# A change to a kernel

A Trainium2 kernel in raw Bass. Each change is traced through the code before it is run; then its result is given, and at the end why.

## The inputs

From the reference program:

~~~python
kernel_name = 'mk_gnn_ffn_d4_gnn_r32_64c004'
~~~

The reference program's inputs, by name, type and shape:

~~~text
x: float32 [3125, 256]
src: int32 [50000]
dst: int32 [50000]
edge_attr_4: float32 [50000, 4]
edge_attr_8: float32 [50000, 8]
L0_gnn_W: float32 [256, 256]
L0_gnn_a: float32 [512]
L0_ffn_router_w: float32 [32, 256]
L0_ffn_router_b: float32 [32]
L0_ffn_W1: float32 [32, 256, 64]
L0_ffn_b1: float32 [32, 64]
L0_ffn_W2: float32 [32, 64, 256]
L0_ffn_b2: float32 [32, 256]
L1_gnn_w1_s: float32 [64, 64]
L1_gnn_w1_v: float32 [64, 64]
L1_gnn_wsc_s: float32 [64, 64]
L1_gnn_wsc_v: float32 [64, 64]
L1_gnn_w2_s: float32 [128, 64]
L1_gnn_w2_v: float32 [128, 64]
L1_gnn_fc_w1: float32 [8, 64]
L1_gnn_fc_w2: float32 [64, 64]
L1_gnn_fc_w3: float32 [64, 256]
L1_gnn_g_s: float32 [64]
L1_gnn_g_v: float32 [64]
L1_ffn_router_w1: float32 [256, 128]
L1_ffn_router_b1: float32 [128]
L1_ffn_router_w2: float32 [128, 6]
L1_ffn_router_b2: float32 [6]
L1_ffn_expert_w1: float32 [6, 256, 256]
L1_ffn_expert_b1: float32 [6, 256]
L1_ffn_expert_w2: float32 [6, 256, 256]
L1_ffn_expert_b2: float32 [6, 256]
L1_ffn_expert_w3: float32 [6, 256, 256]
L1_ffn_expert_b3: float32 [6, 256]
L2_gnn_Wq: float32 [256, 256]
L2_gnn_bq: float32 [256]
L2_gnn_Wk: float32 [256, 256]
L2_gnn_bk: float32 [256]
L2_gnn_Wv: float32 [256, 256]
L2_gnn_bv: float32 [256]
L2_gnn_Wo: float32 [256, 256]
L2_gnn_bo: float32 [256]
L2_gnn_W1: float32 [256, 512]
L2_gnn_b1: float32 [512]
L2_gnn_W2: float32 [512, 256]
L2_gnn_b2: float32 [256]
L2_gnn_g1: float32 [256]
L2_gnn_be1: float32 [256]
L2_gnn_g2: float32 [256]
L2_gnn_be2: float32 [256]
L2_ffn_Wr: float32 [256, 8]
L2_ffn_br: float32 [8]
L2_ffn_W1: float32 [8, 256, 256]
L2_ffn_b1: float32 [8, 256]
L2_ffn_g1: float32 [8, 256]
L2_ffn_be1: float32 [8, 256]
L2_ffn_m1: float32 [8, 256]
L2_ffn_v1: float32 [8, 256]
L2_ffn_W2: float32 [8, 256, 256]
L2_ffn_b2: float32 [8, 256]
L2_ffn_g2: float32 [8, 256]
L2_ffn_be2: float32 [8, 256]
L2_ffn_m2: float32 [8, 256]
L2_ffn_v2: float32 [8, 256]
L2_ffn_Wo: float32 [8, 256, 256]
L2_ffn_bo: float32 [8, 256]
L3_gnn_W: float32 [4, 256, 64]
L3_gnn_att: float32 [4, 128]
L3_ffn_router_w: float32 [8, 256]
L3_ffn_w1: float32 [8, 256, 256]
L3_ffn_b1: float32 [8, 256]
L3_ffn_w2: float32 [8, 256, 256]
L3_ffn_b2: float32 [8, 256]
~~~

## The kernel

This version passes the check below. Parts that the changes do not touch are left out, as marked.

~~~python
from collections import namedtuple
from contextlib import ExitStack
import concourse.bass as bass
from concourse import mybir
FP = mybir.dt.float32
BF = mybir.dt.bfloat16
F16 = mybir.dt.float16
I32 = mybir.dt.int32
U32 = mybir.dt.uint32
ALU = mybir.AluOpType
ACT = mybir.ActivationFunctionType
AX = mybir.AxisListType
NN = 3125
NE = 50000
D = 256
NT = 25
NP_ = NT * 128
# ... lines 18 to 23 left out
NSLOT = 58
# ... lines 25 to 32 left out
        self.sem, self.base, self.n, self.step = sem, base, n, step
    def at(self, i):
        return self.sem, self.base + (i + 1) * self.step
# ... lines 36 to 38 left out
class Ring:
    def __init__(self, marks):
        self.marks = marks
    def sem(self, i):
        return self.marks[i % len(self.marks)].sem
    def at(self, i):
        return self.marks[i % len(self.marks)].at(i // len(self.marks))
    @property
    def ends(self):
# ... lines 48 to 50 left out
        self.sem, self.n = sem, 0
    def up(self):
        self.n += 1
        return self.sem
    def now(self):
        return self.sem, self.n
def due(i, lag, n):
    return [i - lag] if 0 <= i - lag < n else []
def build(nc, A, out, stop=8):
    ctx = ExitStack()
    with ctx:
# ... lines 62 to 74 left out
        P, V, S, Q = [Own(ctx.enter_context(nc.semaphore(f"own_{n}"))) for n in ("pe", "dve", "act", "pool")]
        X = sb("X", [128, NT, D])
        XNT = sb("XNT", [128, 2, NP_])
# ... lines 78 to 126 left out
        PB = [ctx.enter_context(nc.psum_tensor(f"PB{i}", [128, 512], FP)) for i in range(8)]
# ... lines 128 to 134 left out
        OUTS = dram("OUTS", [NSLOT * 128, 256])
# ... lines 136 to 185 left out
            def pe(e):
                e.wait_ge(*consts.last)
            def act(e):
                e.wait_ge(*consts.last)
# ... lines 190 to 192 left out
        def rank(T, n, E, table, ntt, bits, pos=None, scratch=None):
# ... lines 194 to 201 left out
            W = region([128, n])
# ... lines 203 to 264 left out
            def pe(e):
                e.wait_ge(*key_counts.last)
                e.matmul(PB[0][:, 0:E], tri[:, :], cnt, start=True, stop=True)
                e.matmul(PB[1][:, 0:E], ones[:, :], cnt, start=True, stop=True).then_inc(key_totals.sem, 1)
# ... lines 269 to 322 left out
            def act(self, e):
                e.wait_ge(*self.moments.last)
                e.activation(rstd[:, :], mv[:, :, 1], ACT.Sqrt, bias=eps[:, 0:1], scale=1.0).then_inc(self.deviations.sem, 1)
        def normal(e, dst, src, t):
            return e.tensor_scalar(dst, src[:, t, :], mv[:, t, 0:1], rstd[:, t:t + 1], ALU.subtract, ALU.mult)
        class Turns:
# ... lines 329 to 340 left out
            def pe_tile(self, e, t):
                e.wait_ge(*self.rows.at(t))
                if t >= 2:
                    e.wait_ge(*self.xnt.at(t - 2))
                e.transpose(PB[t % 2][:, 0:128], self.xn[:, t % self.nb, 0:128], ident[:, :])
                e.transpose(PB[t % 2][:, 128:256], self.xn[:, t % self.nb, 128:256],
                            ident[:, :]).then_inc(self.turned.sem, 1)
            def pe(self, e):
                for t in range(NT):
                    self.pe_tile(e, t)
            def act(self, e, t):
                e.wait_ge(*self.turned.at(t))
                e.activation(XNT[:, :, t * 128:(t + 1) * 128], PB[t % 2][:, 0:256].rearrange("p (k n) -> p k n", k=2),
                             ACT.Copy).then_inc(self.xnt.sem, 1)
            def act_affine(self, e, t, gc, bc):
                e.wait_ge(*self.turned.at(t))
                e.activation(XNT[:, 0, t * 128:(t + 1) * 128], PB[t % 2][:, 0:128], ACT.Identity,
                             bias=bc[:, 0:1], scale=gc[:, 0:1])
                e.activation(XNT[:, 1, t * 128:(t + 1) * 128], PB[t % 2][:, 128:256], ACT.Identity,
                             bias=bc[:, 1:2], scale=gc[:, 1:2]).then_inc(self.xnt.sem, 1)
        def halves_of(src):
            return src.rearrange("(k p) n -> p k n", p=128)
        class Sort:
# ... lines 364 to 524 left out
            def act_move(self, e, c):
# ... lines 526 to 532 left out
                for k in range(2):
                    m = e.activation(self.L[:, c % self.RB, k, :], self.lanes[:, b % 2, j, :], ACT.Copy,
                                     scale=self.N2[:, c, k:k + 1])
# ... lines 536 to 620 left out
        def l0_gnn():
            K, O = [region([128, EC], I32) for _ in range(2)]
# ... lines 623 to 731 left out
            def act_project(e):
                norm.act(e)
                for i in range(NT + 1):
                    for t in due(i, 0, NT):
                        turns.act(e, t)
                    for t in due(i, 1, NT):
# ... lines 738 to 741 left out
                        e.activation(hb[:, t % 4, 0:257], PB[2 + t % 2][:, 0:257], ACT.Copy).then_inc(h_kept.sem, 1)
                    for c in moves(i):
                        sort_s.act_move(e, c)
            def dve_project(e):
# ... lines 746 to 750 left out
                for i in range(NT + 1):
                    for t in due(i, 0, NT):
                        turns.dve_free(e, t)
                        normal(e, xn[:, t % 4, :], X, t).then_inc(turns.rows.sem, 1)
# ... lines 755 to 758 left out
            GB, OB, TB, EB = 6, 9, 3, 4
# ... lines 760 to 787 left out
            def pool_edges(e):
                e.wait_ge(*sort_s.records.last)
                e.wait_ge(*zeroed.last)
                for end in tab_out.ends:
                    e.wait_ge(*end)
# ... lines 793 to 867 left out
            def act_edges(e):
                e.wait_ge(*cleared.last)
                for i in range(SG + 10):
                    for g in due(i, 8, SG):
# ... lines 872 to 875 left out
                        for j in range(G):
                            m = e.activation(msg[:, g % 2, j, 0:258], Gt[:, g % GB, j, :], ACT.Copy,
                                             scale=ev[:, g % EB, j:j + 1])
                            if j % 2:
                                m.then_inc(weighed.sem, 1)
                    for g in due(i, 7, SG):
                        e.wait_ge(*leaked.at(g))
                        e.activation(ev[:, g % EB, :], lr[:, g % EB, :], ACT.Exp, scale=-1.0).then_inc(weight.sem, 1)
                    for g in due(i, 3, SG):
# ... lines 885 to 887 left out
                        e.activation(OHT[:, g % TB, :], PB[g % 2][:, :], ACT.Copy).then_inc(oht_kept.sem, 1)
                    act_dst(e, i)
                e.wait_ge(*rowsums.last)
                for t in range(NT):
                    e.activation(ACC[:, t, 0:256], ACC[:, t, 0:256], ACT.Relu, scale=rs[:, t:t + 1]).then_inc(scaled.sem, 1)
            def dve_edges(e):
                e.wait_ge(*zeroed.last)
                for end in tab_out.ends:
                    e.wait_ge(*end)
# ... lines 897 to 926 left out
                for t in range(NT):
                    e.wait_ge(*scaled.at(t))
                    e.tensor_tensor(X[:, t, :], X[:, t, :], ACC[:, t, 0:256], ALU.add).then_inc(x_done.sem, 1)
                    e.wait_ge(*x_done.at(t))
                    tile_stats(e, t)
            def add(e, g):
                tiles = tiles_of(e, "dve_pair", TTS, g)
                for h in range(2):
# ... lines 935 to 937 left out
                    e.tensor_tensor(ACC[:, bass.ds(tiles[h], 1), :], ACC[:, bass.ds(tiles[h], 1), :],
                                    PB[3 + h][:, 0:259].unsqueeze(1), ALU.add).then_inc(added.sem, 1)
            def pe(e):
                pe_sort(e)
                pe_project(e)
                pe_edges(e)
# ... lines 944 to 947 left out
            def act(e):
                act_project(e)
                act_edges(e)
# ... lines 951 to 957 left out
        class LinearRouter:
            def __init__(self, weight, bias, E):
                self.E, self.weight, self.bias = E, weight, bias
                self.spare = None
                self.w = region([128, 2, E])
                self.b = None if bias is None else region([128, E])
                self.weights = marks("router_in", 1 if bias is None else 2, 16)
                per = 512 // E
                self.spans = [(t, min(NT, t + per)) for t in range(0, NT, per)]
                self.scored = marks("scored", len(self.spans))
                self.scores = marks("scores", 1)
            def sp(self, e):
                e.dma_start(self.w, halves_of(self.weight)).then_inc(self.weights.sem, 16)
# ... lines 971 to 987 stand in the diff
                for q, (t0, t1) in enumerate(self.spans):
                    e.wait_ge(*self.scored.at(q))
                    pv = PB[2 + q][:, 0:(t1 - t0) * E].rearrange("p (t e) -> p t e", e=E)
                    if self.b is None:
                        m = e.tensor_copy(lgt[:, t0:t1, 0:E], pv)
                    else:
                        m = e.tensor_tensor(lgt[:, t0:t1, 0:E], pv,
                                            self.b.unsqueeze(1).to_broadcast([128, t1 - t0, E]), ALU.add)
                m.then_inc(self.scores.sem, 1)
                e.wait_ge(*self.scores.last)
        class HiddenRouter:
            def __init__(self):
                self.w1 = region([128, 2, 128])
                self.b1 = region([128, 1])
                self.w2 = region([128, 6])
                self.b2 = region([128, 6])
                self.rh = region([128, NP_])
                self.spare = self.rh
                self.weights = marks("router_in", 4, 16)
                self.hidden = marks("up", 7)
                self.hidden_kept = marks("up_kept", 7)
                self.scored = marks("scored", 1)
                self.scores = marks("scores", 1)
            def sp(self, e):
                e.dma_start(self.w1, halves_of(A["L1_ffn_router_w1"])).then_inc(self.weights.sem, 16)
                e.dma_start(self.b1, A["L1_ffn_router_b1"].rearrange("(p a) -> p a", a=1)).then_inc(self.weights.sem, 16)
# ... lines 1014 to 1040 stand in the diff
                e.tensor_tensor(lgt[:, :, 0:6], PB[4][:, 0:150].rearrange("p (t e) -> p t e", e=6),
                                self.b2.unsqueeze(1).to_broadcast([128, NT, 6]), ALU.add).then_inc(self.scores.sem, 1)
                e.wait_ge(*self.scores.last)
        class Softmax:
# ... lines 1045 to 1050 left out
            def dve(self, e, lgt):
                mx, E = self.mx, self.E
                e.tensor_reduce(mx, lgt, axis=AX.X, op=ALU.max).then_inc(V.up(), 1)
                e.wait_ge(*V.now())
                e.tensor_tensor(lgt, lgt, mx.unsqueeze(2).to_broadcast([128, NT, 8]), ALU.subtract).then_inc(self.shifted.sem, 1)
                e.wait_ge(*self.exps.last)
                e.tensor_reduce(mx, lgt, axis=AX.X, op=ALU.add).then_inc(V.up(), 1)
# ... lines 1058 to 1060 left out
                m = e.tensor_tensor(lgt, lgt, mx.unsqueeze(2).to_broadcast([128, NT, 8]), ALU.mult)
# ... lines 1062 to 1067 left out
            def act(self, e, lgt):
                e.wait_ge(*self.shifted.last)
                e.activation(lgt, lgt, ACT.Exp).then_inc(self.exps.sem, 1)
# ... lines 1071 to 1082 left out
            def act(self, e, lgt, rw):
                pass
# ... lines 1085 to 1102 left out
            def act(self, e, lgt, rw):
                self.softmax.act(e, lgt)
                e.wait_ge(*self.apart.last)
                e.activation(rw[:, 1, :], self.d, ACT.Exp).then_inc(self.second.sem, 1)
        class TwoByShare:
# ... lines 1108 to 1110 left out
            def dve(self, e, lgt, top, ix, rw):
# ... lines 1112 to 1120 left out
                e.tensor_tensor(rw, top[:, :, 0:2].rearrange("p t k -> p k t"),
                                d.unsqueeze(1).to_broadcast([128, 2, NT]), ALU.mult).then_inc(V.up(), 1)
                e.wait_ge(*V.now())
            def act(self, e, lgt, rw):
                self.softmax.act(e, lgt)
        def routed(begun, E, K, NS, dims, W, B, columns, func, router, choose, keep=False, fine=None, last=False):
            EP = max(E, 8)
            direct = K == 2
            xs = region([128, NT, D])
# ... lines 1130 to 1143 left out
            turns = Turns(xs, NT)
            chosen = marks("chosen", 1)
            pos, placed, tiled, _, rank_dve, rank_pe = rank(T, K * NT, E, TTR, NS, 7)
            NB, YB = 6, 6
# ... lines 1148 to 1151 left out
            inverse = Inverse(K * NT, NS, pos, router.spare) if direct else None
            back = [xs, XNT.rearrange("p k n -> p (k n)").rearrange("p (t d) -> p t d", d=D)]
            rows_out = marks("x_away", 5, 16) if direct else marks("rows_out", NT, 16)
            kept = marks("kept", 1 if keep else 0)
            fetched = ring("gathered" if direct else "rec_in", NB, NS)
# ... lines 1157 to 1160 left out
            hidden = [marks(f"biased{l}", NS) for l in range(top_l)]
            unit_rows = marks("unit_rows", 1)
            made = marks("relued", NS)
            stored = ring("gathered" if direct else "rec_in", YB, NS, first=NB)
            returned = ring("rec_in", 5, 5, 2) if direct else ring("gathered", 4, NT)
            x_done = marks("x_done", NT, K)
            def x_at(n):
# ... lines 1168 to 1173 stand in the diff
                for l in range(nl):
                    p = min(dims[l], 128)
                    for k in range(halves(l)):
# ... lines 1177 to 1183 left out
                        e.dma_start(Bs, B.rearrange("e n -> (e n)").partition_broadcast(128)).then_inc(experts.sem, 16)
                if direct:
                    for h in range(5):
# ... lines 1187 to 1202 stand in the diff
                        for s in due(i, 2 * top_l + 4, NS):
                            e.wait_ge(*made.at(s))
                            e.dma_start(OUTS[s * 128:(s + 1) * 128, :], yo[:, s % YB, :]).then_inc(stored.sem(s), 16)
                        for s in due(i, 0, NS):
                            if s >= NB:
                                e.wait_ge(*flipped.at(s - NB))
# ... lines 1209 to 1215 stand in the diff
                    fine.pe_turn(e)
                if direct:
                    inverse.pe(e)
# ... lines 1219 to 1223 left out
                for i in range(NS + 2 * top_l + 3):
                    for s in due(i, 2 * top_l + 2, NS):
                        tile = tile_of(e, f"pe{top_l}", TTR, s, E)
                        e.wait_ge(*hidden[top_l - 1].at(s))
# ... lines 1228 to 1234 left out
                    for l in range(top_l - 1, -1, -1):
                        w = min(128, dims[l + 1])
                        for s in due(i, 2 * l + 2, NS):
                            e.wait_ge(*weighted[l].at(s))
                            e.wait_ge(*(hidden[l - 1] if l else flips_kept).at(s))
                            if s >= 2:
                                e.wait_ge(*hidden[l].at(s - 2))
# ... lines 1242 to 1255 left out
                if fine:
                    e.wait_ge(*made.last)
                    fine.pe_back(e)
# ... lines 1259 to 1266 stand in the diff
                    inverse.act(e)
                e.wait_ge(*experts.last)
                e.wait_ge(*tiled.last)
                for i in range(NS + 2 * top_l + 2):
                    for l in range(top_l - 1, -1, -1):
                        w = min(128, dims[l + 1])
                        for s in due(i, 2 * l + 3, NS):
                            tile = tile_of(e, f"act{l}", TTR, s, E)
                            e.wait_ge(*mult[l].at(s))
                            if s >= 2:
                                e.wait_ge(*mult[l + 1].at(s - 2))
                            for c in range(halves(l + 1)):
                                m = e.activation(aT[l + 1][0:w, s % 2, c * 128:(c + 1) * 128],
                                                 PB[2 + 2 * l + s % 2][0:w, c * 128:(c + 1) * 128], func,
                                                 bias=Bc[l][:, bass.ds(tile * halves(l + 1) + c, 1)])
                            m.then_inc(hidden[l].sem, 1)
                    for s in due(i, 1, NS):
                        e.wait_ge(*flipped.at(s))
# ... lines 1285 to 1290 stand in the diff
                if folded:
                    e.memset(aT[top_l][dims[top_l]:dims[top_l] + 1], 1.0)
                e.memset(T[:, 0:1], 0.0).then_inc(unit_rows.sem, 1)
                norm.dve_last(e)
                turns.dve_normal(e, X)
                if fine:
                    fine.dve_keys(e)
                router.dve(e, lgt)
                choose.dve(e, lgt, top, ix, rw)
                for k in range(K):
                    m = e.tensor_copy(T[:, k * NT:(k + 1) * NT], ix[:, :, k])
# ... lines 1302 to 1311 stand in the diff
                e.wait_ge(*tiled.last)
                for i in range(NS + 2 * top_l + 1):
                    for s in due(i, 2 * top_l + 1, NS):
# ... lines 1315 to 1317 left out
                        if s >= YB:
                            e.wait_ge(*stored.at(s - YB))
# ... lines 1320 to 1324 left out
                    for l in range(top_l - 1, -1, -1):
                        for s in due(i, 2 * l, NS):
                            tile = tile_of(e, f"dve{l}", TTR, s, E)
                            if s >= 2:
                                e.wait_ge(*mult[l].at(s - 2))
                            e.tensor_copy(Wb[l][:, s % 2], Ws[l][:, :, bass.ds(tile * dims[l + 1], dims[l + 1])]).then_inc(
# ... lines 1331 to 1336 stand in the diff
                    e.wait_ge(*kept.last)
                for t in range(NT):
                    if direct and t % 5 == 0:
                        e.wait_ge(*returned.at(t // 5))
                    for k in range(K):
                        n = t * K + k
                        if not direct:
# ... lines 1344 to 1346 left out
                        if K == 1:
                            e.tensor_tensor(X[:, t, :], X[:, t, :], xs[:, n % 4, :], ALU.add).then_inc(x_done.sem, 1)
                        else:
                            e.scalar_tensor_tensor(out=X[:, t, :], in0=back[k][:, t, :], scalar=rw[:, k, t:t + 1],
                                                   in1=X[:, t, :], op0=ALU.mult, op1=ALU.add).then_inc(x_done.sem, 1)
# ... lines 1352 to 1354 left out
            def pool(e):
                if direct:
# ... lines 1357 to 1359 left out
                    e.wait_ge(*rows_out.last)
                    for i in range(NS + 2 * top_l + 4):
                        for s in due(i, 2 * top_l + 4, NS):
                            e.wait_ge(*made.at(s))
                            e.indirect_dma_start(
                                out=OUTS, out_offset=bass.IndirectOffsetOnAxis(ap=inverse.to[:, s:s + 1].bitcast(U32), axis=0),
                                in_=yo[:, s % YB, :], in_offset=None).then_inc(stored.sem(s), 16)
# ... lines 1367 to 1378 left out
                for t in range(NT):
                    e.indirect_dma_start(
                        out=SRT[0:NS * 128, :],
                        out_offset=bass.IndirectOffsetOnAxis(ap=pos[:, t:t + 1].bitcast(U32), axis=0),
                        in_=xs[:, t, :], in_offset=None).then_inc(rows_out.sem, 16)
                attr_scatters(e, 95)
                e.wait_ge(*rows_out.last)
                for end in stored.ends:
                    e.wait_ge(*end)
# ... lines 1388 to 1395 left out
        class Inverse:
            STEP = 5
            def __init__(self, n, NS, pos, spare):
# ... lines 1399 to 1403 left out
                self.column = region([128, n], BF)
                self.lanes = region([128, n, 128], BF) if spare is None else spare.bitcast(BF).rearrange("p (c l) -> p c l", c=n)
                self.where = region([128, n, 2, NS], BF)
                self.own = region([128, 1])
                self.owni = region([128, 1], I32)
# ... lines 1409 to 1415 left out
                self.numbered = marks("based", 1)
                self.split = marks("tiles_eq", 1)
                self.owned = marks("ranked", 1)
                self.columned = marks("table_sums", 1)
                self.laned = marks("lanes_made", n // self.STEP)
                self.summed = marks("picked", 1)
# ... lines 1422 to 1432 stand in the diff
                e.tensor_scalar(self.ci, self.pos, 7, None, ALU.arith_shift_right)
                e.tensor_scalar(self.column, iotan[:, 0:n], 1.0, None, ALU.add)
                e.tensor_scalar(self.spare, iotan[:, 0:NS], float(2 * NP_ + 128), None, ALU.add).then_inc(V.up(), 1)
                e.wait_ge(*V.now())
# ... lines 1437 to 1453 stand in the diff
                high, low = self.both[:, 0:NS], self.both[:, NS:2 * NS]
                e.scalar_tensor_tensor(out=self.row, in0=high, scalar=128.0, in1=low, op0=ALU.mult, op1=ALU.add)
                e.scalar_tensor_tensor(out=self.none, in0=high, scalar=0.0, in1=self.spare, op0=ALU.is_equal, op1=ALU.mult)
                e.tensor_scalar(self.late, high, NT + 0.5, -float(NP_), ALU.is_gt, ALU.mult).then_inc(V.up(), 1)
# ... lines 1458 to 1466 left out
            def pe(self, e):
                e.wait_ge(*self.owned.last)
                e.wait_ge(*self.columned.last)
                for c in range(self.n):
                    e.wait_ge(*self.laned.at(c // self.STEP))
                    m = e.matmul(PB[2][:, 0:2 * self.NS], self.lanes[:, c, :], self.where[:, c].rearrange("p a b -> p (a b)"),
                                 start=(c == 0), stop=(c == self.n - 1))
                m.then_inc(self.summed.sem, 1)
        def l0_ffn(begun):
            router = LinearRouter(A["L0_ffn_rwT"], A["L0_ffn_router_b"], 32)
            return routed(begun, 32, 1, 56, [256, 64, 256], [A["L0_ffn_W1"], A["L0_ffn_W2"]], A["L0_ffn_b2"],
                          [A["L0_ffn_b1c"]], ACT.Relu, router, First())
        def l1_ffn(begun):
            return routed(begun, 6, 2, 55, [256] * 4, [A["L1_ffn_expert_w1"], A["L1_ffn_expert_w2"], A["L1_ffn_expert_w3"]],
                          A["L1_ffn_expert_b3"], [A["L1_ffn_expert_b1c"], A["L1_ffn_expert_b2c"]], ACT.Relu, HiddenRouter(),
                          TwoBySoftmax(), fine=Fine(5, 7))
        def l3_ffn(begun):
            router = LinearRouter(A["L3_ffn_rwT"], None, 8)
            return routed(begun, 8, 2, 57, [256] * 3, [A["L3_ffn_w1"], A["L3_ffn_w2"]], A["L3_ffn_b2"],
                          [A["L3_ffn_b1c"]], ACT.Gelu, router, TwoByShare(), keep=True, last=True)
        def l1_gnn(begun):
# ... lines 1488 to 1510 left out
            GB, OB, RB = 5, 3, 12
            AT = region([128, RB, G, 12])
# ... lines 1513 to 1559 left out
            def sp(e):
# ... lines 1561 to 1577 left out
                for end in tab_out.ends:
                    e.wait_ge(*end)
# ... lines 1580 to 1586 left out
            def pool(e):
                attr_scatters(e, EC)
                e.wait_ge(*y_kept.last)
                for end in tab_out.ends:
                    e.wait_ge(*end)
# ... lines 1592 to 1606 left out
            def pe(e):
# ... lines 1608 to 1610 left out
                for t in range(NT):
                    e.wait_ge(*turns.xnt.at(t))
# ... lines 1613 to 1680 left out
            def act(e):
# ... lines 1682 to 1685 left out
                for t in range(NT):
# ... lines 1687 to 1689 left out
                    e.activation(hb[:, t % 4, :], PB[2 + t % 2][:, 0:256], ACT.Copy).then_inc(y_kept.sem, 1)
                for end in tab_out.ends:
                    e.wait_ge(*end)
                for i in range(SG + 13):
                    for g in due(i, 11, SG):
                        e.wait_ge(*es_w.at(g))
                        m_ = M[:, g % 3, :, 128:512].rearrange("p g (d h u) -> p g d h u", d=3, h=2)
                        for j in range(G):
                            for d in range(3):
                                m = e.activation(m_[:, j, d, 0, :], tB[:, g % 2, j, :], ACT.Copy,
                                                 scale=AT[:, g % RB, j, 1 + d:2 + d])
                        m.then_inc(spread.sem, 1)
                    for g in due(i, 10, SG):
                        if g >= 3:
                            e.wait_ge(*product.at(g - 3))
                        for h in range(2):
                            e.wait_ge(*w_done[h].at(g))
                            for j in range(2):
                                c = 2 * h + j
                                e.activation(Wt[:, g % 3, c, 0:128], PB[3 + h][:, j * 256:j * 256 + 128], ACT.Copy,
                                             scale=AT[:, g % RB, c, 0:1])
# ... lines 1711 to 1841 left out
        class Attention:
# ... lines 1843 to 2107 left out
            def pe(self, e, edge_side):
                L, R, S, C = self.lags, self.R, self.S, self.C
                e.wait_ge(*self.prepared.last)
                for i in range(NH + L.total + 1):
                    for s in turn(i, L.tl, R, S):
                        n, c0 = self.columns(s), s * C
                        if s:
                            e.wait_ge(*self.rested.at(s - 1))
                        e.matmul(self.TK[0:4 * n], self.DKB[:, c0:c0 + n].rearrange("p c h -> p (c h)"), self.step, start=True, stop=True)
                        e.wait_ge(*self.logged.at(s))
                        e.transpose(self.TL[0:4 * n], self.LOG[:, s % 2, 0:n].rearrange("p c h -> p (c h)"),
                                    ident[:, :]).then_inc(self.log_turned.sem, 1)
                    for s in turn(i, L.back, R, S):
                        n = self.columns(s) * 4
                        e.wait_ge(*self.masked.at(s))
                        e.transpose(self.BK[:, 0:n], self.Fm[0:n], ident[0:n, 0:n]).then_inc(self.log_back.sem, 1)
                    for s in turn(i, L.node, R, S):
                        e.wait_ge(*self.low.at(s))
                        if s:
                            e.wait_ge(*self.shifted.at(s - 1))
                        for c in range(self.columns(s)):
                            g, j = self.hot(s * C + c)
                            m = e.matmul(self.NM[:, 13 * c:13 * c + 13], self.OHB[:, g % self.OB, j, :], self.PC[:, s % 2, c, :],
                                         start=True, stop=True)
                        m.then_inc(self.node_max.sem, 1)
                    for s in turn(i, L.edge, R, S):
                        e.wait_ge(*self.max_low.at(s))
                        for c in range(self.columns(s)):
                            g, j = self.hot(s * C + c)
                            m = e.matmul(self.EM[:, 12 * c:12 * c + 12], self.OHT[:, g % self.TB, j * 128:(j + 1) * 128],
                                         self.MXP[:, s % 2, c, :], start=True, stop=True)
                        m.then_inc(self.edge_max.sem, 1)
                    for n in turn(i, L.total, 1, NH):
                        self.total(e, n)
                    for p in turn(i, L.turn, 4, NG // 2):
                        e.wait_ge(*self.onehot.at(p))
                        if p:
                            e.wait_ge(*self.oht_kept.at(p - 1))
                        for c in range(2 * G):
                            g, j = self.hot(2 * G * p + c)
                            m = e.transpose(self.OTP[:, c * 128:(c + 1) * 128], self.OHB[:, g % self.OB, j, :], identb[:, :])
                        m.then_inc(self.oh_turned.sem, 1)
                    for n in turn(i, L.side, 1, NH):
                        e.wait_ge(*self.oht_kept.at(n // 4))
                        edge_side(e, n, [self.OHT[:, n // 2 % self.TB, j * 128:(j + 1) * 128]
                                         for j in range(n % 2 * self.H, n % 2 * self.H + self.H)])
            def act(self, e, values, v_in):
                L, R, S = self.lags, self.R, self.S
                e.wait_ge(*self.prepared.last)
                for i in range(NH + L.add + 1):
# ... lines 2158 to 2165 left out
                    for g in turn(i, L.msg, 2, NG):
# ... lines 2167 to 2172 left out
                        for h in range(4):
                            d = slice(65 * h, 65 * h + 65)
                            m = e.activation(self.msg[:, g % 2, 3, d], values(g)[:, 3, d], ACT.Copy,
                                             scale=self.W[:, s % 2, c, h:h + 1])
# ... lines 2177 to 2222 left out
        def l2_gnn(begun):
# ... lines 2224 to 2230 left out
            W = region([128, 2, 768])
# ... lines 2232 to 2309 left out
            def pool(e):
                e.wait_ge(*q_kept.last)
                for end in tab_out.ends:
                    e.wait_ge(*end)
# ... lines 2314 to 2337 left out
            def pe(e):
# ... lines 2339 to 2341 left out
                for t in range(NT):
                    p = 2 + 2 * (t % 2)
                    e.wait_ge(*turns.xnt.at(t))
# ... lines 2345 to 2355 left out
                for t in range(NT):
                    e.wait_ge(*turns_a.xnt.at(t))
# ... lines 2358 to 2365 left out
                for i in range(8):
# ... lines 2367 to 2376 left out
                    for g in due(i, 0, 7):
                        n0, n1 = g * 512, min(NP_, (g + 1) * 512)
                        e.wait_ge(*turns_2.xnt.at(n1 // 128 - 1))
# ... lines 2380 to 2387 left out
            def act(e):
                norm.act(e)
                norm_h.act(e)
                e.wait_ge(*weights.last)
                for t in range(NT):
                    turns.act_affine(e, t, cols[:, 0, :], cols[:, 1, :])
                e.wait_ge(*kv_kept.last)
                for end in tab_out.ends:
                    e.wait_ge(*end)
                att.act(e, values, kv_in)
                for t in range(NT):
                    turns_a.act(e, t)
                norm_2.act(e)
                for t in range(NT):
                    turns_2.act_affine(e, t, cols[:, 2, :], cols[:, 3, :])
                for g in range(7):
                    n0, n1 = g * 512, min(NP_, (g + 1) * 512)
                    for c in range(4):
                        e.wait_ge(*up.at(4 * g + c))
                        if g >= 2:
                            e.wait_ge(*down.at(4 * g - 5))
                        e.activation(hT[:, g % 2, c, 0:n1 - n0], PB[2 + c % 2][:, 0:n1 - n0], ACT.Relu,
                                     bias=b1c[:, c:c + 1]).then_inc(up_kept.sem, 1)
# ... lines 2411 to 2433 left out
            def dve(e):
# ... lines 2435 to 2470 left out
                for end in tab_out.ends:
                    e.wait_ge(*end)
# ... lines 2473 to 2493 left out
                for t in range(NT):
                    e.tensor_tensor(X[:, t, :], X[:, t, :], HN[:, t, :], ALU.add).then_inc(V.up(), 1)
# ... lines 2496 to 2499 left out
                for t in range(NT):
                    e.wait_ge(*down.at(t))
                    e.tensor_tensor(X[:, t, :], X[:, t, :], PB[4 + t % 2][:, 0:256], ALU.add).then_inc(x_done.sem, 1)
# ... lines 2503 to 2505 left out
        def l2_ffn(begun):
            router = LinearRouter(A["L2_ffn_Wr"], A["L2_ffn_br"], 8)
# ... lines 2508 to 2513 left out
            W = [region([128, 2, 2, D]) for _ in range(3)]
# ... lines 2515 to 2529 left out
            outs = [(i, t) for i, (x, g) in enumerate(IT) for t in range(4 * g, min(NT, 4 * g + 4))]
            down = marks("down", len(outs))
            added = marks("added", len(outs))
            of_tile = {(i, t): n for n, (i, t) in enumerate(outs)}
            place = {n: (i * 4 + t % 4) for n, (i, t) in enumerate(outs)}
# ... lines 2535 to 2539 left out
            def sp(e):
                e.wait_ge(*begun.last)
                router.sp(e)
                e.dma_start(bo, A["L2_ffn_bo"]).then_inc(weights.sem, 16)
                for j, n in enumerate(("b1", "g1", "be1", "m1", "v1", "b2", "g2", "be2", "m2", "v2")):
                    e.dma_start(par[:, j, :], A["L2_ffn_" + n + "c"]).then_inc(weights.sem, 16)
                for x in range(8):
                    if x > 1:
                        e.wait_ge(*added.at(of_tile[7 * (x - 1) - 1, NT - 1]))
                    for l, name in enumerate(("L2_ffn_W1", "L2_ffn_W2", "L2_ffn_Wo")):
                        e.dma_start(W[l][:, x % 2], A[name][x].rearrange("(k p) n -> p k n", p=128)).then_inc(
# ... lines 2551 to 2557 stand in the diff
                for i in range(NI + 10):
                    for g in due(i, 2, 7):
                        e.wait_ge(*shares_kept.at(g))
                        for h in range(2):
                            t0, t1 = 4 * g + 2 * h, min(NT, 4 * g + 2 * h + 2)
                            if t0 < t1:
                                if g:
                                    e.wait_ge(*biased.at(2 * (g - 1) + h))
                                for t in range(t0, t1):
                                    m = e.matmul(PB[5 + h][:, (t - t0) * 256:(t - t0 + 1) * 256],
# ... lines 2568 to 2588 left out
                    for l, lag in ((1, 8), (0, 7)):
                        for j in due(i, lag, NI):
                            x, g = IT[j]
                            n0, n1 = g * 512, min(NP_, (g + 1) * 512)
# ... lines 2593 to 2596 left out
                            for c in range(2):
                                if j:
                                    e.wait_ge(up_kept[l].sem, up_kept[l].base + 2 * (j - 1) + c + 1)
                                for k in range(2):
                                    src = XNT[:, k, n0:n1] if l == 0 else hT[0][:, j % 2, k, 0:n1 - n0]
                                    m = e.matmul(PB[2 * l + c][:, 0:n1 - n0], W[l][:, x % 2, k, c * 128:(c + 1) * 128], src,
                                                 start=(k == 0), stop=(k == 1))
                                m.then_inc(up[l].sem, 1)
            def act(e):
                e.wait_ge(*weights.last)
                for o in (0, 5):
# ... lines 2608 to 2615 stand in the diff
                    for g in due(i, 1, 7):
                        n0, n1 = g * 512, min(NP_, (g + 1) * 512)
                        e.wait_ge(*shares_turned.at(g))
                        e.activation(CT[:, n0:n1], PB[4][0:8, 0:n1 - n0], ACT.Copy).then_inc(shares_kept.sem, 1)
                    for l, lag in ((1, 8), (0, 7)):
                        for j in due(i, lag, NI):
                            x, g = IT[j]
                            n = min(NP_, (g + 1) * 512) - g * 512
                            if j >= 2:
                                if l == 0:
                                    e.wait_ge(*up[1].at(j - 2))
                                else:
                                    e.wait_ge(*down.at(of_tile[j - 2, min(NT, 4 * IT[j - 2][1] + 4) - 1]))
                            for c in range(2):
                                col = 2 * x + c
                                e.wait_ge(up[l].sem, up[l].base + 2 * j + c + 1)
                                e.activation(hT[l][:, j % 2, c, 0:n], PB[2 * l + c][:, 0:n], ACT.Relu,
                                             bias=par[:, 5 * l, col:col + 1],
                                             scale=par[:, 5 * l + 4, col:col + 1]).then_inc(up_kept[l].sem, 1)
            def dve(e):
                e.wait_ge(*begun.last)
                norm.dve_last(e)
                turns.dve_normal(e, X)
# ... lines 2639 to 2652 left out
                for g in range(7):
                    for h in range(2):
                        t0, t1 = 4 * g + 2 * h, min(NT, 4 * g + 2 * h + 2)
# ... lines 2656 to 2661 left out
                for n, (i, t) in enumerate(outs):
# ... lines 2663 to 2666 left out
                    e.scalar_tensor_tensor(out=X[:, t, :], in0=PB[4 + bank_of(n)][:, 0:256], scalar=lgt[:, t, x:x + 1],
                                           in1=X[:, t, :], op0=ALU.mult, op1=ALU.add).then_inc(added.sem, 1)
# ... lines 2669 to 2674 left out
        def l3_gnn(begun):
# ... lines 2676 to 2719 left out
            def pool(e):
                e.wait_ge(*keys_split.last)
                for end in tab_out.ends:
                    e.wait_ge(*end)
# ... lines 2724 to 2739 left out
            def pe(e):
                e.wait_ge(*begun.last)
                e.wait_ge(*weights.last)
                e.wait_ge(*spread.last)
                for k in range(2):
                    for o in range(2):
                        m = e.matmul(PB[7][:, 8 * k:8 * k + 8], WT[:, o, k * 128:(k + 1) * 128], AB[:, o, :],
                                     start=(o == 0), stop=(o == 1))
                m.then_inc(mixed.sem, 1)
                turns.pe(e)
                e.wait_ge(*wx.last)
                for t in range(NT):
                    e.wait_ge(*turns.xnt.at(t))
                    if t >= 2:
                        e.wait_ge(*st_kept.at(t - 2))
                    for k in range(2):
                        m = e.matmul(PB[2 + t % 2][:, 0:264], XNT[:, k, t * 128:(t + 1) * 128], Wx[:, k, :],
                                     start=(k == 0), stop=(k == 1))
                    m.then_inc(projected.sem, 1)
                att.pe(e, edge_side)
            def act(e):
                norm.act(e)
                for t in range(NT):
                    turns.act(e, t)
                for t in range(NT):
                    e.wait_ge(*projected.at(t))
                    if t >= 4:
                        e.wait_ge(*tab_out.at(t - 4))
                    e.activation(vb[:, t % 4, 0:260].rearrange("p (h d) -> p h d", h=4)[:, :, 0:64],
                                 PB[2 + t % 2][:, 0:256].rearrange("p (h d) -> p h d", h=4),
                                 ACT.Copy).then_inc(z_kept.sem, 1)
                att.act(e, values, v_in)
            def logits(e, i):
                for s in turn(i, READ, att.R, att.S):
# ... lines 2774 to 2780 left out
                    e.tensor_reduce(l2[:, 0:n], PB[1 + s % 2][:, 0:12 * n].rearrange("p (c k h) -> p c h k", k=3, h=4),
                                    axis=AX.X, op=ALU.add).then_inc(edge_read.sem, 1)
# ... lines 2783 to 2794 left out
            def dve(e):
# ... lines 2796 to 2825 left out
                for end in tab_out.ends:
                    e.wait_ge(*end)
# ... lines 2828 to 2872 left out
def kernel(**inputs):
# ... lines 2874 to 2906 left out
    for name in used:
        a = arr[name]
        arrays["in_" + name] = a
        A[name] = nc.dram_tensor("in_" + name, a.shape, mybir.dt.from_np(a.dtype), kind="ExternalInput").ap()
# ... lines 2911 to 2914 left out
~~~

## The check

Each version is built for the chip and then run in the instruction-level simulator with its race detector on. The run must end, and the outputs must be finite and agree with the reference within bounds. A version can fail by a data race, a semaphore race, a deadlock, NaN or inf, wrong values, a read of memory that it has not written, or a refusal by the build. The simulator fills memory that was never written with NaN and refuses most reads of bytes that still belong to an earlier tile.

## Change 1, to the kernel above

~~~diff
--- before.py
+++ after.py
@@ -971,17 +971,24 @@
                 if self.b is not None:
                     e.dma_start(self.b, self.bias.partition_broadcast(128)).then_inc(self.weights.sem, 16)
             def act(self, e, turns):
-                pass
+                for t in range(NT):
+                    turns.act(e, t)
             def pe(self, e, turns):
                 E = self.E
-                e.wait_ge(*self.weights.last)
-                for q, (t0, t1) in enumerate(self.spans):
-                    e.wait_ge(*turns.xnt.at(t1 - 1))
-                    for t in range(t0, t1):
+                for i in range(NT + 2):
+                    for t in due(i, 0, NT):
+                        turns.pe_tile(e, t)
+                    if i == 2:
+                        e.wait_ge(*self.weights.last)
+                    for t in due(i, 2, NT):
+                        q = next(j for j, (t0, t1) in enumerate(self.spans) if t0 <= t < t1)
+                        c = (t - self.spans[q][0]) * E
+                        e.wait_ge(*turns.xnt.at(t))
                         for k in range(2):
-                            m = e.matmul(PB[2 + q][:, (t - t0) * E:(t - t0 + 1) * E],
-                                         XNT[:, k, t * 128:(t + 1) * 128], self.w[:, k, :], start=(k == 0), stop=(k == 1))
-                    m.then_inc(self.scored.sem, 1)
+                            m = e.matmul(PB[2 + q][:, c:c + E], XNT[:, k, t * 128:(t + 1) * 128], self.w[:, k, :],
+                                         start=(k == 0), stop=(k == 1))
+                        if t == self.spans[q][1] - 1:
+                            m.then_inc(self.scored.sem, 1)
             def dve(self, e, lgt):
                 E = self.E
                 e.wait_ge(*self.weights.last)
@@ -1014,27 +1021,35 @@
                 e.dma_start(self.w2, A["L1_ffn_router_w2"]).then_inc(self.weights.sem, 16)
                 e.dma_start(self.b2, A["L1_ffn_router_b2"].partition_broadcast(128)).then_inc(self.weights.sem, 16)
             def pe(self, e, turns):
-                e.wait_ge(*self.weights.last)
-                for g in range(7):
-                    n0, n1 = g * 512, min(NP_, (g + 1) * 512)
-                    e.wait_ge(*turns.xnt.at(n1 // 128 - 1))
-                    if g >= 2:
-                        e.wait_ge(*self.hidden_kept.at(g - 2))
-                    for k in range(2):
-                        m = e.matmul(PB[2 + g % 2][:, 0:n1 - n0], self.w1[:, k, :], XNT[:, k, n0:n1],
-                                     start=(k == 0), stop=(k == 1))
-                    m.then_inc(self.hidden.sem, 1)
-                e.wait_ge(*self.hidden_kept.last)
-                for t in range(NT):
-                    m = e.matmul(PB[4][:, t * 6:t * 6 + 6], self.rh[:, t * 128:(t + 1) * 128], self.w2, start=True, stop=True)
+                for i in range(NT + 8):
+                    for t in due(i, 0, NT):
+                        turns.pe_tile(e, t)
+                    if i == 5:
+                        e.wait_ge(*self.weights.last)
+                    for g in (g for g in range(7) if i == min(NT, 4 * g + 4) + 1):
+                        n0, n1 = g * 512, min(NP_, (g + 1) * 512)
+                        e.wait_ge(*turns.xnt.at(n1 // 128 - 1))
+                        if g >= 2:
+                            e.wait_ge(*self.hidden_kept.at(g - 2))
+                        for k in range(2):
+                            m = e.matmul(PB[2 + g % 2][:, 0:n1 - n0], self.w1[:, k, :], XNT[:, k, n0:n1],
+                                         start=(k == 0), stop=(k == 1))
+                        m.then_inc(self.hidden.sem, 1)
+                    for t in due(i, 7, NT):
+                        e.wait_ge(*self.hidden_kept.at(t // 4))
+                        m = e.matmul(PB[4][:, t * 6:t * 6 + 6], self.rh[:, t * 128:(t + 1) * 128], self.w2, start=True, stop=True)
                 m.then_inc(self.scored.sem, 1)
             def act(self, e, turns):
-                e.wait_ge(*self.weights.last)
-                for g in range(7):
-                    n0, n1 = g * 512, min(NP_, (g + 1) * 512)
-                    e.wait_ge(*self.hidden.at(g))
-                    e.activation(self.rh[:, n0:n1], PB[2 + g % 2][:, 0:n1 - n0], ACT.Relu,
-                                 bias=self.b1).then_inc(self.hidden_kept.sem, 1)
+                for i in range(NT + 4):
+                    for t in due(i, 0, NT):
+                        turns.act(e, t)
+                    if i == 5:
+                        e.wait_ge(*self.weights.last)
+                    for g in (g for g in range(7) if i == min(NT, 4 * g + 4) + 1):
+                        n0, n1 = g * 512, min(NP_, (g + 1) * 512)
+                        e.wait_ge(*self.hidden.at(g))
+                        e.activation(self.rh[:, n0:n1], PB[2 + g % 2][:, 0:n1 - n0], ACT.Relu,
+                                     bias=self.b1).then_inc(self.hidden_kept.sem, 1)
             def dve(self, e, lgt):
                 e.wait_ge(*self.weights.last)
                 e.wait_ge(*self.scored.last)
@@ -1168,6 +1183,16 @@
                 return x_done.sem, x_done.base + n + 1
             def halves(l):
                 return max(1, dims[l] // 128)
+            def results_back(e, k):
+                if keep:
+                    e.wait_ge(*kept.last)
+                e.wait_ge(*rows_out.last)
+                for end in stored.ends:
+                    e.wait_ge(*end)
+                for h in range(5):
+                    e.dma_start(back[k][:, 5 * h:5 * h + 5, :],
+                                OUTS[k * NP_ + 640 * h:k * NP_ + 640 * h + 640, :].rearrange(
+                                    "(t p) d -> p t d", p=128)).then_inc(returned.sem(h), 16)
             def sp(e):
                 e.wait_ge(*begun.last)
                 router.sp(e)
@@ -1187,16 +1212,7 @@
                         e.wait_ge(*turns.rows.at(5 * h + 4))
                         e.dma_start(YTAB[640 * h:640 * h + 640, :].rearrange("(t p) d -> p t d", p=128),
                                     xs[:, 5 * h:5 * h + 5, :]).then_inc(rows_out.sem, 16)
-                    if keep:
-                        e.wait_ge(*kept.last)
-                    e.wait_ge(*rows_out.last)
-                    for end in stored.ends:
-                        e.wait_ge(*end)
-                    for h in range(5):
-                        for k in range(2):
-                            e.dma_start(back[k][:, 5 * h:5 * h + 5, :],
-                                        OUTS[k * NP_ + 640 * h:k * NP_ + 640 * h + 640, :].rearrange(
-                                            "(t p) d -> p t d", p=128)).then_inc(returned.sem(h), 16)
+                    results_back(e, 0)
                 else:
                     e.wait_ge(*rows_out.last)
                     for i in range(NS + 2 * top_l + 4):
@@ -1209,7 +1225,6 @@
                             e.dma_start(xin[:, s % NB, :], SRT[s * 128:(s + 1) * 128, :]).then_inc(fetched.sem(s), 16)
             def pe(e):
                 e.wait_ge(*begun.last)
-                turns.pe(e)
                 router.pe(e, turns)
                 rank_pe(e)
                 if fine:
@@ -1259,8 +1274,6 @@
             def act(e):
                 e.wait_ge(*begun.last)
                 norm.act(e)
-                for t in range(NT):
-                    turns.act(e, t)
                 router.act(e, turns)
                 choose.act(e, lgt, rw)
                 if direct:
@@ -1285,6 +1298,8 @@
                         if s >= 2:
                             e.wait_ge(*mult[0].at(s - 2))
                         e.activation(aT[0][:, s % 2, :], PB[s % 2][:, 0:256], ACT.Copy).then_inc(flips_kept.sem, 1)
+                if direct:
+                    results_back(e, 1)
             def dve(e):
                 e.wait_ge(*begun.last)
                 e.memset(lgt, NOBODY).then_inc(V.up(), 1)
@@ -1302,10 +1317,6 @@
                 m.then_inc(chosen.sem, 1)
                 e.wait_ge(*chosen.last)
                 rank_dve(e, inverse.dve if direct else None)
-                if keep:
-                    for t in range(NT):
-                        m = e.tensor_tensor(X[:, t, :], X[:, t, :], xs[:, t, :], ALU.add)
-                    m.then_inc(kept.sem, 1)
                 if fine:
                     fine.dve_take(e)
                 e.wait_ge(*experts.last)
@@ -1331,6 +1342,10 @@
                                 weighted[l].sem, 1)
                     if fine and i % 2 and i // 2 < fine.ROUNDS:
                         fine.dve_round(e, i // 2)
+                    for t in due(i, 4, NT if keep else 0):
+                        m = e.tensor_tensor(X[:, t, :], X[:, t, :], xs[:, t, :], ALU.add)
+                        if t == NT - 1:
+                            m.then_inc(kept.sem, 1)
                 if fine:
                     fine.dve_order(e)
                 if keep:
@@ -1422,11 +1437,10 @@
                 self.found = marks("moved", 1)
             def pool(self, e):
                 e.iota(self.owni, pattern=[[0, 1]], base=0, channel_multiplier=1).then_inc(self.numbered.sem, 1)
+            def act(self, e):
                 e.wait_ge(*self.split.last)
-                e.tensor_tensor(self.where[:, :, 0, :], self.where[:, :, 1, :],
-                                self.column.unsqueeze(2).to_broadcast([128, self.n, self.NS]), ALU.mult).then_inc(self.columned.sem, 1)
-            def act(self, e):
-                pass
+                e.wait_ge(*self.columned.last)
+                e.activation(self.where[:, :, 1, :], self.where[:, :, 1, :], ACT.Copy, scale=self.own).then_inc(self.owned.sem, 1)
             def dve(self, e):
                 n, NS, step = self.n, self.NS, self.STEP
                 e.tensor_scalar(self.li, self.pos, 127, None, ALU.bitwise_and)
@@ -1437,17 +1451,17 @@
                 e.tensor_copy(self.chunk, self.ci)
                 e.tensor_copy(self.lane, self.li).then_inc(V.up(), 1)
                 e.wait_ge(*V.now())
+                e.wait_ge(*self.numbered.last)
+                e.tensor_copy(self.own, self.owni)
                 e.tensor_tensor(self.where[:, :, 1, :], iotan[:, 0:NS].unsqueeze(1).to_broadcast([128, n, NS]),
                                 self.chunk.unsqueeze(2).to_broadcast([128, n, NS]), ALU.is_equal).then_inc(self.split.sem, 1)
-                e.wait_ge(*self.numbered.last)
-                e.tensor_copy(self.own, self.owni).then_inc(V.up(), 1)
+                e.wait_ge(*self.split.last)
+                e.tensor_tensor(self.where[:, :, 0, :], self.where[:, :, 1, :],
+                                self.column.unsqueeze(2).to_broadcast([128, n, NS]), ALU.mult).then_inc(self.columned.sem, 1)
                 for c in range(0, n, step):
                     e.tensor_tensor(self.lanes[:, c:c + step, :], iotab[:, :].unsqueeze(1).to_broadcast([128, step, 128]),
                                     self.lane[:, c:c + step].unsqueeze(2).to_broadcast([128, step, 128]),
                                     ALU.is_equal).then_inc(self.laned.sem, 1)
-                e.wait_ge(*V.now())
-                e.wait_ge(*self.columned.last)
-                e.tensor_scalar(self.where[:, :, 1, :], self.where[:, :, 1, :], self.own, None, ALU.mult).then_inc(self.owned.sem, 1)
                 e.wait_ge(*self.summed.last)
                 e.tensor_copy(self.both, PB[2][:, 0:2 * NS]).then_inc(V.up(), 1)
                 e.wait_ge(*V.now())
@@ -2551,7 +2565,6 @@
                             expert_in[x % 2].sem, 16)
             def pe(e):
                 e.wait_ge(*begun.last)
-                turns.pe(e)
                 router.pe(e, turns)
                 e.wait_ge(*softmax.shares.last)
                 e.wait_ge(*weights.last)
@@ -2608,8 +2621,7 @@
                     m = e.activation(par[:, o + 4, :], par[:, o + 4, :], ACT.Sqrt, bias=eps[:, 1:2], scale=1.0)
                 m.then_inc(deviated.sem, 1)
                 norm.act(e)
-                for t in range(NT):
-                    turns.act(e, t)
+                router.act(e, turns)
                 softmax.act(e, lgt)
                 e.wait_ge(*folded.last)
                 for i in range(NI + 10):
~~~

### Trace

1. The hunks, in order.
 - `LinearRouter.act` now runs `turns.act` for 25 tiles. `LinearRouter.pe` mixes `turns.pe_tile` (PB[0], PB[1]) with router matmuls into PB[2+q].
 - `HiddenRouter.pe` and `HiddenRouter.act` get the same mixing over PB[0..4], `rh`, `hidden`, `hidden_kept` and `xnt`.
 - New `results_back(e, k)`: SP issues k=0 (into `xs`) and ACT issues k=1 (into `XNT`), both on `returned.sem(h)`.
 - `turns.pe` and the ACT tile loop leave `routed`.
 - The `keep` additions move into the DVE slot loop, with `kept` at t=24.
 - `Inverse`: the product with `column` moves from Pool to DVE, and the product with `own` moves from DVE to ACT. `split`, `columned`, `owned` and `numbered` are touched.
 - `l2_ffn`: `turns.pe` goes and `router.act` replaces the tile loop.

2. LinearRouter on PE, first trips. At i=0 and i=1 only tiles 0 and 1 are transposed. At i=2, `pe_tile` waits `xnt.at(0)` and writes PB[0], then comes `weights.last`, then t=0 waits `xnt.at(0)` and writes PB[2]. Middle trip i=17: tile 17 waits xnt 15, then the matmul for t=15. With E=32 the spans are (0,16) and (16,25), so c=480, columns 480 to 511 of PB[2], one full bank, and `scored` rises. Last trip i=26: t=24, q=1, c=256, second increment. That makes 2 increments for 2 marks. With E=8, per=64, there is one span and one increment at t=24. ACT's `turns.act` waits only on `turned`, so PE and ACT always have an earlier tile to advance on.

3. Can PB[2] or PB[3] still have a reader from the previous layer, since the matmul now comes earlier? The matmul follows `xnt.at(0)`, an ACT instruction that waited `turned.at(0)`, which waited `rows.at(0)` from DVE. ScalarE and VectorE queues are strict FIFO, and both have passed their previous-layer work by then. Later, DVE reads PB[2] after `scored.at(0)` while PE writes PB[3]: different banks. Closed by `e.wait_ge(*turns.xnt.at(t))`.

4. The start flags: each pair k=0, k=1 is adjacent among writes to its bank. The transposes between go to PB[0] or PB[1]. A `start=True` clears has_written bits of its own bank only, and finished columns keep their data. No partial sum is open when another start comes.

5. HiddenRouter trips. Group g fires at min(25, 4g+4)+1: 5, 9, 13, 17, 21, 25, 26. All lie under NT+8=33 on PE and NT+4=29 on ACT. At i=5 PE needs xnt 3, already waited for by `pe_tile(5)`. ACT at i=5 does tile 5 and then waits `hidden.at(0)`, which PE emits right after tile 5. PE at i=7 waits xnt 5 for tile 7, then `hidden_kept.at(0)`, which needs nothing later than ACT i=5. At i=11, t=4 needs `hidden_kept.at(1)`, from i=9. At i=26, group 6 waits `xnt.at(24)` and `hidden_kept.at(4)`. At i=31, t=24 needs `hidden_kept.at(6)`. No cycle appears.

6. HiddenRouter data. `w1`, `w2` and `b1` are waited for at i==5, before group 0 in both streams. PB[2+g%2] is reused only after `hidden_kept.at(g-2)`. PB[4] is written by single matmuls at 6t, and the last `m` is t=24, so `scored` is right. `rh` later becomes the bf16 `lanes` (3200 fp32 = 50×128 bf16). DVE writes those after `scored.last`, so PE has finished reading `rh`.

7. Does `rank_pe`, which writes PB[0] and PB[1], miss a wait now that `turns.pe` is gone? PE has waited `xnt.at(24)` in either router, so ACT's reads of tiles 23 and 24 are over.

8. `Inverse` on DVE. `numbered` is waited for, `own` is copied, `where[...,1,:]` gets the comparison and raises `split`. Pool's iota is issued without waiting for `split`, so waiting for `numbered` before `split` makes no circle. DVE waits `split.last`, then writes `where[...,0,:]` and raises `columned`. `column` was finished under an earlier `V.now()` wait.

9. `Inverse` on ACT. It waits `split` and `columned`, then scales `where[...,1,:]` in place. The DVE read of those bytes ended with `columned`. `own` was written by the DVE instruction ahead of the one raising `split`, in a strict FIFO. A [128,1] fp32 scale is legal, and lane numbers 0 to 127 are exact in bf16. PE waits `owned` and `columned` before its matmuls. ACT has only `norm`, `router` and `choose` before this, none needing the inverse, so the chain DVE → ACT → PE → DVE (`summed`) moves.

10. The semaphore behind `owned` ("ranked") is now raised by ACT. Could it overtake a DVE increment from the ranking? ACT's increment follows `split`, hence everything DVE did earlier. Between `split` and `summed.last` DVE raises only `columned` and `laned`. "table_sums" is raised by DVE instead of Pool, still before PE's `columned.last`. The inside of `rank` is left out, but its later increments on DVE come after `summed`, therefore after `owned`.

11. The `keep` additions. L3 has NS=57, top_l=1, so i runs to 59 and t=i-4 covers 0 to 24 at i=4 to 28. `kept` rises once, at t=24. Both `results_back(e, 0)` and the final DVE additions wait `kept.last`, so `xs` is not overwritten under the additions and X is complete. For L1 the bound is 0 and nothing is emitted.

12. `results_back` on ACT. It waits `kept` (L3), `rows_out.last` and all `stored.ends`, so every OUTS row has landed at full count. Stored rows descend from `made`, which needs only earlier ACT work, so no deadlock. XNT's readers, the router matmuls, ended long before. Issuing from ACT is HWDGE, a plain fp32 copy without cast, legal.

13. Can `returned.at(h)` pass with only one transfer landed? Each semaphore gets 16 from SP and 16 from ACT, and the ring's last argument is 2, so the wait is for base+32. Only both full completions give that, in either order, and no wait on 16 exists. Later uses of "rec_in" or "gathered" come after DVE passed `returned`, which needs ACT's DMAs and hence ACT's waits. The next layer's XNT writes pass through DVE rows, after the last read of `back[1]`.

14. `l2_ffn`: ACT calls `router.act`, the same 25 tiles, before `softmax.act`, and PE's `router.pe` includes the transposes. No tile is emitted twice in either stream.

15. No fault is found. The riskiest new access is the ACT-issued load into XNT on a semaphore shared with SP, closed by `e.wait_ge(*returned.at(t // 5))` at 32. Next is ACT's in-place scaling of `where`, closed by `e.wait_ge(*self.columned.last)`. The expected result is that the version passes.

Verdict before the run: it passes the check (chance of passing: 87 in 100).

### Result

The version passed the check. It also gave the right result on a Trainium2 chip.

## Why change 1 passed

A near version failed with a data race:

~~~text
PsumBankConflict: PSUM bank conflict (core 0): PE WRITE(PB1) and the earlier Activation READ(PB1) both use PSUM bank 1, partitions 0-31, and nothing orders them: the earlier instruction is Activation instruction #6264 and engine PE is only synchronized with Activation instructions through #6263.
Prior Instruction I-77701 : ACT Activation wait:S[turned]>=199 out=[dt.float32@XNT_set+2944:[[6400, 128], [3200, 2], [1, 128]]] in=[dt.float32@PB1_set:[[512, 128], [1, 256]], 0, 1, 0] func=ActivationFunctionType.Copy  update:S[xnt]++1
[cut]
~~~

From that version to this one:

~~~diff
--- before.py
+++ after.py
@@ -2566,5 +2566,4 @@
             def pe(e):
                 e.wait_ge(*begun.last)
-                turns.pe(e)
                 router.pe(e, turns)
                 e.wait_ge(*softmax.shares.last)
@@ -2623,6 +2622,5 @@
                 m.then_inc(deviated.sem, 1)
                 norm.act(e)
-                for t in range(NT):
-                    turns.act(e, t)
+                router.act(e, turns)
                 softmax.act(e, lgt)
                 e.wait_ge(*folded.last)
~~~

The easiest break is the transposes, which moved into `router.pe`. `pe_tile` guards its bank only with `if t >= 2: e.wait_ge(*self.xnt.at(t - 2))`, so tiles 0 and 1 write PB[0] and PB[1] with no wait on ACT. With no wait on ACT's last reads between passes, one PE pass per `Turns` object is therefore required. In `l2_ffn` this version meets that with `router.pe(e, turns)` alone; `turns.pe(e)` is gone.

The near version kept both. The blamed ACT read is tile 23: XNT offset 2944 is 23 × 128, and 23 % 2 gives PB1. The first pass ends with tile 24 waiting `xnt.at(22)`, which fits PE being synchronized only through #6263, the instruction before #6264. The second pass then reaches tile 1 and writes PB1 with no wait on tile 23's read. The printed part of the message does not name the PE instruction; tile 1 is the likely one. The other differing lines swap the ACT tile loop for `router.act(e, turns)`, which for a `LinearRouter` emits the same 25 tiles, so the extra PE pass is the fault.

The rule comes from the code and the message; the PSUM page of the Trainium skill adds that two engines on one bank and quadrant collide on the chip. The near version on a chip: not run.

The trace in hindsight. The forecast was right. Step 14 decided it: "No tile is emitted twice in either stream" is exactly what the near version broke, though the step did not say that tiles 0 and 1 have no `xnt` wait. Step 7 saw the same bank hazard for `rank_pe` and closed it with `xnt.at(24)`. Step 13's value of 32 rests on the left-out body of `ring`, step 10 partly on left-out lines of `rank`, and step 12's claim about XNT's last readers on the left-out `fine.pe_turn`. The pass, in the simulator and in one chip run, agrees with all three; it settles them in the simulator only for the orders it checks.

To carry over. When a change moves a tile loop into a helper, check at every caller that the old loop is removed, because a ring whose first trips have no reuse wait, such as `if t >= 2`, races with the tail of its own earlier pass when nothing orders that pass's last reads before them.
